# Start-up warm-up and split first weight load, rebalanced projection schedule across head pairs, router epsilon folded into the expert add, and split overflow-path waits

A Trainium2 kernel in raw Bass for eight cores, reviewed for correctness before it was run.

## The reference

~~~python
import numpy as np
import jax
import jax.numpy as jnp
def _softmax(x, axis=-1):
    return jax.nn.softmax(x, axis=axis)
def _gelu(x):
    return jax.nn.gelu(x, approximate=True)
def _silu(x):
    return jax.nn.silu(x)
def _sigmoid(x):
    return jax.nn.sigmoid(x)
def _layernorm(x, axis=-1, eps=1e-5):
    m = jnp.mean(x, axis=axis, keepdims=True)
    v = jnp.var(x, axis=axis, keepdims=True)
    return (x - m) / jnp.sqrt(v + eps)
def _scatter_add(tgt, idx, src, axis=0):
    return tgt.at[idx].add(src)
def _segment_sum(src, seg, n):
    return jax.ops.segment_sum(src, seg, n)
kernel_name = 'mk_seq_postln_d1_jaxref_1024_1cb6d5'
def setup_inputs(seed: int = 0):
    np.random.seed(seed)
    _w = jnp.asarray
    def _L0_attn_setup():
        import jax, jax.numpy as jnp
        import numpy as np
        NUM_HEADS = 16
        key = jax.random.key(seed)
        kx, kq, kk, kv = jax.random.split(key, 4)
        N, S, D = (2, 4096, 1024)
        scale = 1.0 / np.sqrt(D)
        x = jax.random.normal(kx, (N, S, D), dtype=jnp.float32)
        Wq = jax.random.normal(kq, (D, D), dtype=jnp.float32) * scale
        Wk = jax.random.normal(kk, (D, D), dtype=jnp.float32) * scale
        Wv = jax.random.normal(kv, (D, D), dtype=jnp.float32) * scale
        return {'x': x, 'Wq': Wq, 'Wk': Wk, 'Wv': Wv}
    _L0_attn_in = _L0_attn_setup()
    def _L0_ffn_setup():
        import jax, jax.numpy as jnp
        import numpy as np
        HIDDEN = 1024
        NUM_EXPERTS = 16
        TOP_K = 6
        EPS = 1e-10
        key = jax.random.key(seed)
        k1, k2, k3, k4 = jax.random.split(key, 4)
        tokens = jax.random.normal(k1, (4, 2048, HIDDEN), dtype=jnp.float32)
        bound = 1.0 / np.sqrt(HIDDEN)
        router_w = jax.random.uniform(k2, (NUM_EXPERTS, HIDDEN), jnp.float32, -bound, bound)
        router_b = jax.random.uniform(k3, (NUM_EXPERTS,), jnp.float32, -bound, bound)
        expert_w = jax.random.normal(k4, (NUM_EXPERTS, HIDDEN, HIDDEN), dtype=jnp.float32) / np.sqrt(HIDDEN)
        return {'tokens': tokens, 'router_w': router_w, 'router_b': router_b, 'expert_w': expert_w}
    _L0_ffn_in = _L0_ffn_setup()
    _d = {
        "L0_attn_x": _L0_attn_in["x"],
        "L0_attn_Wq": _L0_attn_in["Wq"],
        "L0_attn_Wk": _L0_attn_in["Wk"],
        "L0_attn_Wv": _L0_attn_in["Wv"],
        "L0_ffn_router_w": _L0_ffn_in["router_w"],
        "L0_ffn_router_b": _L0_ffn_in["router_b"],
        "L0_ffn_expert_w": _L0_ffn_in["expert_w"],
    }
    _x0 = _d["L0_attn_x"]
    _d["L0_attn_x"] = jax.random.normal(jax.random.fold_in(jax.random.key(seed), 1), (4, 4096, 1024), dtype=_x0.dtype)
    del _x0
    return _d
def reference(L0_attn_x, L0_attn_Wq, L0_attn_Wk, L0_attn_Wv, L0_ffn_router_w, L0_ffn_router_b, L0_ffn_expert_w):
    def _L0_attn_ref(x, Wq, Wk, Wv):
        import jax, jax.numpy as jnp
        import numpy as np
        NUM_HEADS = 16
        N, S, D = x.shape
        H = NUM_HEADS
        hd = D // H
        q = (x @ Wq.T).reshape(N, S, H, hd).transpose(0, 2, 1, 3)
        k = (x @ Wk.T).reshape(N, S, H, hd).transpose(0, 2, 1, 3)
        v = (x @ Wv.T).reshape(N, S, H, hd).transpose(0, 2, 1, 3)
        energy = jnp.einsum('nhqd,nhkd->nhqk', q, k)
        attn = jax.nn.softmax(energy / jnp.sqrt(jnp.float32(hd)), axis=3)
        out = jnp.einsum('nhql,nhld->nhqd', attn, v)
        return out.transpose(0, 2, 1, 3).reshape(N, S, D)
    def _L0_ffn_ref(tokens, router_w, router_b, expert_w):
        import jax, jax.numpy as jnp
        import numpy as np
        HIDDEN = 1024
        NUM_EXPERTS = 16
        TOP_K = 6
        EPS = 1e-10
        B, S, H = tokens.shape
        E = expert_w.shape[0]
        T = B * S
        logits = jnp.einsum('bsh,eh->bse', tokens, router_w) + router_b
        probs = jax.nn.softmax(logits, axis=-1)
        top_p, top_i = jax.lax.top_k(probs, TOP_K)
        top_p = top_p / (jnp.sum(top_p, axis=-1, keepdims=True) + EPS)
        x = tokens.reshape(T, H)
        flat_i = top_i.reshape(T, TOP_K)
        flat_p = top_p.reshape(T, TOP_K)
        gate = jnp.zeros((T, E), dtype=flat_p.dtype)
        gate = gate.at[jnp.arange(T)[:, None], flat_i].add(flat_p)
        acc = jnp.maximum(jnp.sum(gate, axis=-1), EPS)
        out = jnp.zeros_like(x)
        for e in range(E):
            out = out + x @ expert_w[e] * gate[:, e:e + 1]
        out = (out / acc[:, None]).reshape(B, S, H)
        out = out + EPS * jnp.sum(top_p, axis=-1, keepdims=True)
        return out
    x = L0_attn_x
    x = _layernorm(x + _L0_attn_ref(x, L0_attn_Wq, L0_attn_Wk, L0_attn_Wv), axis=-1)
    x = _layernorm(x + _L0_ffn_ref(x, L0_ffn_router_w, L0_ffn_router_b, L0_ffn_expert_w), axis=-1)
    return x
~~~

## The kernel before

This version passed the check below.

~~~python
import numpy as np
import ml_dtypes
import concourse.bass as bass
import concourse.mybir as mybir
from concourse.bass_utils import run_bass_kernel_spmd
dt = mybir.dt
AF = mybir.ActivationFunctionType
ALU = mybir.AluOpType
AX = mybir.AxisListType
BF16 = ml_dtypes.bfloat16
D = 1024
SQ = 4096
TOK = 2048
NE = 16
CH = 8
NPAIR = 8
NSEC = SQ // 512
NKC = SQ // 128
NQB = TOK // 256
NT = TOK // 128
WPB = NKC // 2
LEAD = 3
NWIN = NPAIR * NQB * WPB
EPS_LN = 1e-5
EPS_MOE = 1e-10
ABSENT = 256.0
SLOTS = 64
NPE = NE // 2
NU = NPE * NT
VW = 66
RING = 6
class Line:
    def __init__(self, sem):
        self.sem = sem
        self.n = 0
        self.fns = []
        self.passed = {}
    def do(self, fn):
        self.fns.append(fn)
    def tick(self, fn):
        self.n += 1
        self.fns.append(lambda e: fn(e).then_inc(self.sem, 1))
        return (self.sem, self.n)
    def wait(self, token):
        if token is None:
            return
        sem, v = token
        if self.passed.get(id(sem), 0) >= v:
            return
        self.passed[id(sem)] = v
        self.fns.append(lambda e: e.wait_ge(sem, v))
def build():
    nc = bass.Bass("TRN2", target_bir_lowering=False)
    d_xs = nc.dram_tensor("xs", [NSEC, 128, 4096], dt.float32, kind="ExternalInput").ap()
    d_xtm = nc.dram_tensor("xtm", [TOK, D], dt.float32, kind="ExternalInput").ap()
    d_wp = nc.dram_tensor("wp", [NPAIR, 128, 3072], dt.float32, kind="ExternalInput").ap()
    d_rw = nc.dram_tensor("rw", [128, CH * NE], dt.float32, kind="ExternalInput").ap()
    d_rb = nc.dram_tensor("rb", [128, 2 * NE], dt.float32, kind="ExternalInput").ap()
    d_ew = nc.dram_tensor("ew", [NE, 128, CH * D], dt.float32, kind="ExternalInput").ap()
    d_cb = nc.dram_tensor("cb", [128, 384], dt.bfloat16, kind="ExternalInput").ap()
    d_ci = nc.dram_tensor("ci", [128, 144], dt.float32, kind="ExternalInput").ap()
    d_y = nc.dram_tensor("y", [TOK, D], dt.float32, kind="ExternalOutput").ap()
    cms = []
    def alloc(name, shape, dtype, psum=False):
        cm = nc.psum_tensor(name, shape, dtype) if psum else nc.sbuf_tensor(name, shape, dtype)
        cms.append(cm)
        return cm.__enter__()
    def mksem(name):
        cm = nc.semaphore(name)
        cms.append(cm)
        return cm.__enter__()
    CB = alloc("s_CB", [128, 384], dt.bfloat16)
    CI = alloc("s_CI", [128, 144], dt.float32)
    idb, before, ones = CB[:, 0:128], CB[:, 128:256], CB[:, 256:384]
    rwb = alloc("s_rwb", [128, CH * NE], dt.bfloat16)
    rb2 = alloc("s_rb2", [128, 2 * NE], dt.float32)
    XT = alloc("s_XT", [128, NSEC * 4096], dt.bfloat16)
    ACC = alloc("s_ACC", [128, NT * D], dt.float32)
    KV = alloc("s_KV", [128, 2 * (SQ + NKC * 2 * VW + TOK)], dt.bfloat16)
    WP = alloc("s_WP", [128, 2 * 3072], dt.bfloat16)
    PR = alloc("s_PR", [128, RING * 1024], dt.bfloat16)
    X1B = alloc("s_X1B", [128, 2 * D], dt.bfloat16)
    OB = alloc("s_OB", [128, 264], dt.float32)
    TMP = alloc("s_TMP", [128, 256], dt.float32)
    RZ = alloc("s_RZ", [128, 4], dt.float32)
    GT = alloc("s_GT", [128, NT * NE], dt.float32)
    RK = alloc("s_RK", [128, NT * NE], dt.float32)
    CNT = alloc("s_CNT", [1, NT * NE], dt.float32)
    G3 = alloc("s_G3", [128, NT * NE * 3], dt.bfloat16)
    SB = alloc("s_SB", [128, 2 * NE], dt.bfloat16)
    GR = alloc("s_GR", [128, 2 * NE], dt.float32)
    GS = alloc("s_GS", [128, 4], dt.float32)
    OGS = alloc("s_OGS", [128, 1], dt.float32)
    FLG = alloc("s_FLG", [1, 2 * NPE], dt.int32)
    EP2 = alloc("s_EP2", [128, NT], dt.float32)
    ST = alloc("s_ST", [128, 12], dt.float32)
    MV = alloc("s_MV", [128, NT * 2], dt.float32)
    LV = alloc("s_LV", [128, NT], dt.float32)
    RS = alloc("s_RS", [128, NT], dt.float32)
    LG = alloc("s_LG", [128, 32], dt.float32)
    EX = alloc("s_EX", [128, 32], dt.float32)
    SL = alloc("s_SL", [128, 32], dt.float32)
    M8 = alloc("s_M8", [128, 16], dt.float32)
    SM = alloc("s_SM", [128, 20], dt.float32)
    PS = alloc("s_PS", [128, 4096], dt.float32, psum=True)
    def bank(i, w=512):
        return PS[:, i * 512: i * 512 + w]
    def kt_buf(c):
        return KV[:, (c % 2) * SQ: (c % 2 + 1) * SQ]
    VOFF = 2 * SQ
    VSZ = NKC * 2 * VW
    def v_buf(c):
        return KV[:, VOFF + (c % 2) * VSZ: VOFF + (c % 2 + 1) * VSZ]
    QOFF = VOFF + 2 * VSZ
    def q_buf(c):
        return KV[:, QOFF + (c % 2) * TOK: QOFF + (c % 2 + 1) * TOK]
    def w_buf(c, m):
        o = (c % 2) * 3072 + m * 1024
        return WP[:, o: o + 1024]
    def xsec(s):
        return XT[:, s * 4096: (s + 1) * 4096]
    def acc(t, lo=0, hi=D):
        return ACC[:, t * D + lo: t * D + hi]
    EWB = [XT[:, 16384:24576], XT[:, 24576:32768], KV[:, 0:8192], KV[:, 8192:16384]]
    gC = mksem("gC")
    gK = mksem("gK")
    gX = [mksem(f"gX{s}") for s in range(NSEC)]
    gW = [mksem("gW0"), mksem("gW1")]
    gE = [mksem(f"gE{i}") for i in range(4)]
    yA = [mksem(f"yA{i}") for i in range(NQB)]
    yO = mksem("yO")
    T = Line(mksem("tS"))
    V = Line(mksem("vS"))
    S = Line(mksem("sS"))
    G = Line(mksem("pS"))
    Y = Line(mksem("yS"))
    def load(line, dst, src, sem):
        line.do(lambda e: e.dma_start(out=dst, in_=src).then_inc(sem, 16))
    def vdrain():
        V.do(lambda v: v.drain())
    w_tok = {}
    x_tok = {}
    def load_w(c, gate=None):
        G.wait(gate)
        load(G, WP[:, (c % 2) * 3072: (c % 2 + 1) * 3072], d_wp[c], gW[c % 2])
        for m in range(3):
            w_tok[(c, m)] = (gW[c % 2], 16 * (c // 2 + 1))
    load(G, WP[:, 0:1024], d_wp[0][:, 0:1024], gK)
    w_tok[(0, 0)] = (gK, 16)
    for s in range(NSEC):
        load(G, xsec(s), d_xs[s], gX[s])
        x_tok[s] = (gX[s], 16)
        if s == 0:
            load(G, WP[:, 1024:3072], d_wp[0][:, 1024:3072], gW[0])
            w_tok[(0, 1)] = w_tok[(0, 2)] = (gW[0], 16)
    load_w(1)
    load(G, rwb[:, :], d_rw, gC)
    load(G, CB[:, :], d_cb, gC)
    load(G, CI[:, :], d_ci, gC)
    load(G, rb2[:, :], d_rb, gC)
    const_tok = (gC, 64)
    x0_tok = {}
    Y.wait(x_tok[NSEC - 2])
    for t in range(NT):
        load(Y, acc(t), d_xtm[t * 128:(t + 1) * 128, :], yA[t // 2])
        x0_tok[t // 2] = (yA[t // 2], 32)
    V.do(lambda v: v.memset(KV[:, VOFF:VOFF + 2 * VSZ], 1.0))
    vdrain()
    free = {b: [] for b in range(8)}
    fill_banks = [[7, 2, 3]]
    fu = [0]
    k_tok, q_tok, v_tok = {}, {}, {}
    unfinished = [False]
    def claim(b):
        for tok in free[b]:
            T.wait(tok)
    def fill_bank():
        b = fill_banks[0][fu[0] % len(fill_banks[0])]
        fu[0] += 1
        claim(b)
        return b
    def unit_kq(c, s, m):
        b = fill_bank()
        T.wait(w_tok[(c, m)])
        T.wait(x_tok[s])
        for dc in range(CH):
            def mm(t, dc=dc):
                return t.matmul(bank(b), w_buf(c, m)[:, dc * 128:(dc + 1) * 128],
                                xsec(s)[:, dc * 512:(dc + 1) * 512],
                                start=(dc == 0), stop=(dc == CH - 1))
            unfinished[0] = dc < CH - 1
            if dc < CH - 1:
                T.do(mm)
            else:
                done = T.tick(mm)
            if dc < CH - 1:
                yield 1
        V.wait(done)
        dst = (kt_buf(c) if m == 0 else q_buf(c))[:, s * 512:(s + 1) * 512]
        tok = V.tick(lambda v: v.tensor_copy(dst, bank(b)))
        free[b] = [tok]
        (k_tok if m == 0 else q_tok)[(c, s)] = tok
        yield 1
    def unit_v(c, s):
        b = fill_bank()
        T.wait(w_tok[(c, 2)])
        T.wait(x_tok[s])
        for tt in range(4):
            for dc in range(CH):
                def mm(t, dc=dc, tt=tt):
                    return t.matmul(
                        PS[:, b * 512 + tt * 128: b * 512 + (tt + 1) * 128],
                        xsec(s)[:, dc * 512 + tt * 128: dc * 512 + (tt + 1) * 128],
                        w_buf(c, 2)[:, dc * 128:(dc + 1) * 128],
                        start=(dc == 0), stop=(dc == CH - 1))
                if (tt, dc) != (3, CH - 1):
                    T.do(mm)
                else:
                    done = T.tick(mm)
                unfinished[0] = (tt, dc) != (3, CH - 1)
                if dc % 4 == 3 and unfinished[0]:
                    yield 1
        V.wait(done)
        dst = v_buf(c).rearrange("p (k h w) -> p k h w", h=2, w=VW)[:, s * 4:(s + 1) * 4, :, 0:64]
        src = bank(b).rearrange("p (k h w) -> p k h w", h=2, w=64)
        tok = V.tick(lambda v: v.tensor_copy(dst, src))
        free[b] = [tok]
        v_tok[(c, s)] = tok
        yield 1
    def run(unit):
        for _ in unit:
            pass
    act = {}
    pending = []
    def fill(steps):
        while steps > 0:
            if not pending:
                break
            if next(pending[0], None) is None:
                pending.pop(0)
                continue
            steps -= 1
            if not unfinished[0]:
                break
    def next_up(units):
        i = 1 if unfinished[0] else 0
        pending[i:i] = units
    def settle():
        while unfinished[0]:
            next(pending[0])
    def need(table, key):
        while key not in table:
            if next(pending[0], None) is None:
                pending.pop(0)
        return table[key]
    order = [(0, qb, 4 * s + 2 * k) for s in range(NSEC) for qb in range(LEAD) for k in range(2)]
    order += [(c, qb, 2 * w) for c in range(NPAIR) for qb in range(NQB) for w in range(WPB)
              if c > 0 or qb >= LEAD]
    NLEAD = LEAD * WPB
    def slot_of(n):
        return n % 2 if n < NLEAD + 2 else (n - NLEAD - 2) % 3
    def acc_bank(c, qb):
        return (6, 4, 5)[qb] if c == 0 and qb < LEAD else 6
    def scores(n):
        c, qb, kc = order[n]
        i = slot_of(n)
        claim(2 * i)
        claim(2 * i + 1)
        T.wait(need(k_tok, (c, kc // 4)))
        T.wait(need(q_tok, (c, qb // 2)))
        for k in range(2):
            for h in range(2):
                def mm(t, h=h, k=k):
                    rows = slice(h * 64, (h + 1) * 64)
                    o = (2 * i + h) * 512 + k * 256
                    return t.matmul(PS[:, o:o + 256],
                                    kt_buf(c)[rows, (kc + k) * 128:(kc + k + 1) * 128],
                                    q_buf(c)[rows, qb * 256:(qb + 1) * 256],
                                    start=True, stop=True, tile_position=(h * 64, 0))
                if (k, h) == (1, 1):
                    done = T.tick(mm)
                else:
                    T.do(mm)
        S.wait(done)
        act[n] = S.tick(lambda s: s.activation(
            PR[:, (n % RING) * 1024:(n % RING + 1) * 1024],
            PS[:, i * 1024:(i + 1) * 1024], AF.Exp, bias=-3.0, scale=0.125))
        free[2 * i] = free[2 * i + 1] = [act[n]]
    def values(n):
        c, qb, kc = order[n]
        T.wait(act[n])
        T.wait(need(v_tok, (c, kc // 4)))
        ab = acc_bank(c, qb)
        if kc == 0:
            claim(ab)
        for k in range(2):
            for h in range(2):
                for q in range(2):
                    def mm(t, h=h, q=q, k=k):
                        o = ab * 512 + (h * 2 + q) * VW
                        p = (n % RING) * 1024 + h * 512 + k * 256 + q * 128
                        v0 = ((kc + k) * 2 + h) * VW
                        return t.matmul(PS[:, o:o + 65], PR[:, p:p + 128],
                                        v_buf(c)[:, v0:v0 + 65],
                                        start=(kc + k == 0 and h == 0 and q == 0),
                                        stop=(kc + k == NKC - 1), skip_group_check=True)
                    if kc + k == NKC - 1 and h == 1 and q == 1:
                        epilogue(c, qb, T.tick(mm))
                    else:
                        T.do(mm)
    epi_tok = {}
    def epilogue(c, qb, done):
        ob = OB[:, :]
        vdrain()
        V.wait(done)
        ab = acc_bank(c, qb)
        tok = V.tick(lambda v: v.tensor_copy(
            ob.rearrange("p (g w) -> p g w", w=VW)[:, :, 0:65],
            bank(ab, 264).rearrange("p (g w) -> p g w", w=VW)[:, :, 0:65]))
        free[ab] = [tok]
        epi_tok[(c, qb)] = tok
        V.wait(x0_tok[qb])
        o = ob.rearrange("p (h q w) -> p h q w", h=2, w=VW)
        rz = RZ[:, :].rearrange("p (h q) -> p h q", h=2)
        tmp = TMP[:, :].rearrange("p (h q w) -> p h q w", h=2, w=64)
        a = ACC[:, qb * 2 * D:(qb + 1) * 2 * D].rearrange("p (q w) -> p q w", q=2)
        vdrain()
        V.do(lambda v: v.reciprocal(rz, o[:, :, :, 64]))
        vdrain()
        for h in range(2):
            V.do(lambda v, h=h: v.tensor_tensor(
                tmp[:, h], o[:, h, :, 0:64],
                rz[:, h].unsqueeze(2).to_broadcast([128, 2, 64]), ALU.mult))
        vdrain()
        for h in range(2):
            lo = (2 * c + h) * 64
            V.do(lambda v, h=h, lo=lo: v.tensor_tensor(
                a[:, :, lo:lo + 64], tmp[:, h], a[:, :, lo:lo + 64], ALU.add))
    xa_tok, x1_tok, x1t_tok, gate_tok, mv_tok, rs_tok = {}, {}, {}, {}, {}, {}
    def mv(t, k):
        return MV[:, t * 2 + k: t * 2 + k + 1]
    def stats(t):
        vdrain()
        for k in range(2):
            V.do(lambda v, k=k: v.bn_stats(ST[:, k * 6:(k + 1) * 6], acc(t, k * 512, (k + 1) * 512)))
        vdrain()
        mv_tok[t] = V.tick(lambda v: v.bn_aggr(MV[:, t * 2: t * 2 + 2], ST[:, :]))
    def rstd(t, n):
        S.wait(mv_tok[t + n - 1])
        var = MV[:, t * 2:(t + n) * 2].rearrange("p (i k) -> p i k", k=2)[:, :, 1]
        S.do(lambda s: s.activation(LV[:, t:t + n], var, AF.Ln, bias=eps_ap[:, :], scale=1.0))
        S.do(lambda s: s.drain())
        tok = S.tick(lambda s: s.activation(RS[:, t:t + n], LV[:, t:t + n], AF.Exp,
                                            bias=0.0, scale=-0.5))
        for i in range(n):
            rs_tok[t + i] = tok
    eps_ap = alloc("s_eps", [128, 1], dt.float32)
    V.do(lambda v: v.memset(eps_ap[:, :], EPS_LN))
    def x1b(t):
        return XT[:, t * D:(t + 1) * D]
    def x1t(t):
        return X1B[:, (t % 2) * D:(t % 2 + 1) * D]
    def normal1(t):
        V.wait(rs_tok[t])
        x1_tok[t] = V.tick(lambda v: v.tensor_scalar(x1b(t), acc(t), mv(t, 0), RS[:, t:t + 1],
                                                     ALU.subtract, ALU.mult))
        G.wait(x1_tok[t])
        xa_tok[t] = G.tick(lambda g: g.tensor_scalar(acc(t), acc(t), mv(t, 0), RS[:, t:t + 1],
                                                     ALU.subtract, ALU.mult))
    def turn1(t, half):
        T.wait(x1_tok[t])
        T.wait(const_tok)
        b = fill_bank()
        for cc in range(4):
            def mm(t_, cc=cc):
                d0 = (half * 4 + cc) * 128
                return t_.matmul(PS[:, b * 512 + cc * 128: b * 512 + (cc + 1) * 128],
                                 x1b(t)[:, d0:d0 + 128], idb, start=True, stop=True)
            if cc < 3:
                T.do(mm)
            else:
                done = T.tick(mm)
        unfinished[0] = False
        V.wait(done)
        dst = x1t(t)[:, half * 512:(half + 1) * 512]
        x1t_tok[t] = V.tick(lambda v: v.tensor_copy(dst, bank(b)))
        free[b] = [x1t_tok[t]]
        yield 1
    lg_tok = {}
    ex_tok = {}
    later = {}
    step = [0]
    def at(m, fn):
        later.setdefault(m, []).append(fn)
    def logits(qb):
        b = fill_bank()
        T.wait(x1t_tok[qb * 2 + 1])
        for i in range(2):
            t = qb * 2 + i
            for dc in range(CH):
                def mm(t_, t=t, i=i, dc=dc):
                    return t_.matmul(PS[:, b * 512 + i * NE: b * 512 + (i + 1) * NE],
                                     x1t(t)[:, dc * 128:(dc + 1) * 128],
                                     rwb[:, dc * NE:(dc + 1) * NE],
                                     start=(dc == 0), stop=(dc == CH - 1))
                if (i, dc) != (1, CH - 1):
                    T.do(mm)
                else:
                    done = T.tick(mm)
        V.wait(done)
        V.wait(const_tok)
        V.wait(gate_tok[qb - 1] if qb else None)
        assert qb == 0 or qb - 1 in gate_tok
        free[b] = [V.tick(lambda v: v.tensor_tensor(LG[:, :], bank(b, 2 * NE), rb2[:, :], ALU.add))]
        l3 = LG[:, :].rearrange("p (i e) -> p i e", i=2)
        vdrain()
        V.do(lambda v: v.reduce_max(SM[:, 0:2], l3, axis=AX.X))
        vdrain()
        lg_tok[qb] = V.tick(lambda v: v.tensor_tensor(
            l3, l3, SM[:, 0:2].unsqueeze(2).to_broadcast([128, 2, NE]), ALU.subtract))
        pieces = gating(qb)
        at(step[0] + 2, lambda: router_exp(qb))
        for k in range(2):
            at(step[0] + 3 + k, lambda: next(pieces))
        at(step[0] + 8, lambda: next_up([ranks(qb)]))
        yield 1
    def router_exp(qb):
        S.wait(lg_tok[qb])
        ex_tok[qb] = S.tick(lambda s: s.activation(EX[:, :], LG[:, :], AF.Exp, bias=0.0, scale=1.0))
    def gating(qb):
        V.wait(ex_tok[qb])
        e3 = EX[:, :].rearrange("p (i e) -> p i e", i=2)
        s3 = SL[:, :].rearrange("p (i e) -> p i e", i=2)
        m3 = M8[:, :].rearrange("p (i k) -> p i k", i=2)
        def sm(k):
            return SM[:, k * 2:(k + 1) * 2]
        def wide(ap):
            return ap.unsqueeze(2).to_broadcast([128, 2, NE])
        def step_on(fn):
            tok = G.tick(fn)
            G.wait(tok)
            return tok
        G.wait(rank_tok[qb - 1] if qb else None)
        V.do(lambda v: v.reduce_sum(sm(1), e3, axis=AX.X))
        for i in range(2):
            V.do(lambda v, i=i: v.max(M8[:, i * 8:(i + 1) * 8], EX[:, i * NE:(i + 1) * NE]))
        vdrain()
        V.do(lambda v: v.reciprocal(sm(2), sm(1)))
        V.do(lambda v: v.reduce_sum(sm(3), m3[:, :, 0:6], axis=AX.X))
        top = V.tick(lambda v: v.tensor_tensor(s3, e3, m3[:, :, 5:6].to_broadcast([128, 2, NE]),
                                               ALU.is_ge))
        vdrain()
        V.do(lambda v: v.tensor_tensor(sm(4), sm(3), sm(2), ALU.mult))
        vdrain()
        V.do(lambda v: v.tensor_scalar(sm(5), sm(4), EPS_MOE, None, ALU.add))
        vdrain()
        V.do(lambda v: v.reciprocal(sm(6), sm(5)))
        vdrain()
        yield
        V.do(lambda v: v.tensor_tensor(sm(7), sm(4), sm(6), ALU.mult))
        V.do(lambda v: v.tensor_tensor(sm(8), sm(2), sm(6), ALU.mult))
        vdrain()
        V.do(lambda v: v.tensor_scalar(EP2[:, qb * 2:(qb + 1) * 2], sm(7), EPS_MOE, None, ALU.mult))
        V.do(lambda v: v.tensor_scalar(sm(9), sm(7), EPS_MOE, None, ALU.max))
        vdrain()
        V.do(lambda v: v.reciprocal(sm(1), sm(9)))
        vdrain()
        scale = V.tick(lambda v: v.tensor_tensor(sm(3), sm(8), sm(1), ALU.mult))
        G.wait(top)
        G.wait(scale)
        G.do(lambda g: g.tensor_copy(SB[:, :], SL[:, :]))
        for i in range(2):
            e1 = EX[:, i * NE:(i + 1) * NE]
            step_on(lambda g, i=i, e1=e1: g.tensor_scalar(e1, e1, SM[:, 6 + i:7 + i], None, ALU.mult))
        g3 = GT[:, qb * 32:(qb + 1) * 32].rearrange("p (i e) -> p i e", i=2)
        step_on(lambda g: g.tensor_tensor(g3, s3, e3, ALU.mult))
        gt = GT[:, qb * 32:(qb + 1) * 32]
        parts = G3[:, qb * 96:(qb + 1) * 96].rearrange("p (e k) -> p e k", k=3)
        step_on(lambda g: g.tensor_copy(parts[:, :, 0], gt))
        step_on(lambda g: g.tensor_tensor(GR[:, :], gt, parts[:, :, 0], ALU.subtract))
        step_on(lambda g: g.tensor_copy(parts[:, :, 1], GR[:, :]))
        step_on(lambda g: g.tensor_tensor(GR[:, :], GR[:, :], parts[:, :, 1], ALU.subtract))
        gate_tok[qb] = step_on(lambda g: g.tensor_copy(parts[:, :, 2], GR[:, :]))
        yield
    rank_tok = {}
    def ranks(qb):
        T.wait(gate_tok[qb])
        b = fill_bank()
        T.do(lambda t: t.matmul(bank(b, 32), before, SB[:, :], start=True, stop=True))
        done = T.tick(lambda t: t.matmul(PS[:, b * 512 + 32:b * 512 + 64], ones, SB[:, :],
                                         start=True, stop=True))
        unfinished[0] = False
        V.wait(done)
        V.do(lambda v: v.scalar_tensor_tensor(RK[:, qb * 32:(qb + 1) * 32], SL[:, :], -ABSENT,
                                              bank(b, 32), ALU.mult, ALU.add))
        rank_tok[qb] = V.tick(lambda v: v.tensor_copy(
            CNT[:, qb * 32:(qb + 1) * 32], PS[0:1, b * 512 + 32:b * 512 + 64]))
        free[b] = [rank_tok[qb]]
        vdrain()
        if qb == NQB - 1:
            at(step[0] + 2, flags)
        yield 1
    e_tok, eps_tok = {}, {}
    p_tok, pt_tok, gs_tok, xs_tok, e_end, hi_tok, lo_tok, sc_tok = ({} for _ in range(8))
    YB, GB, OB2, MB = (0, 1, 2), 4, (3, 6), 7
    def load_e(e, gates=()):
        for gate in gates:
            G.wait(gate)
        load(G, EWB[e % 4], d_ew[e], gE[e % 4])
        e_tok[e] = (gE[e % 4], 16 * (e // 4 + 1))
    def put(u):
        return WP[:, 4096 + (u % 3) * 128: 4096 + (u % 3 + 1) * 128]
    def xs(u):
        return WP[:, (u % 3) * 1024:(u % 3 + 1) * 1024]
    def pts(u):
        return PR[:, 4096 + (u % 4) * 128: 4096 + (u % 4 + 1) * 128]
    def hi(u):
        return PR[:, (u % 2) * 1024:(u % 2 + 1) * 1024]
    def lo(u):
        return PR[:, 2048 + (u % 2) * 1024: 2048 + (u % 2 + 1) * 1024]
    OXS, OPUT, OPT = WP[:, 3072:4096], WP[:, 4480:4608], PR[:, 4608:4736]
    OX, OG3 = WP[:, 4608:5632], WP[:, 5632:5638]
    def put_op(v, dst, rank, first):
        return v.tensor_tensor(
            dst.rearrange("p (i s) -> p i s", i=2),
            CI[:, first:first + SLOTS].unsqueeze(1).to_broadcast([128, 2, SLOTS]),
            rank.unsqueeze(2).to_broadcast([128, 2, SLOTS]),
            ALU.is_equal)
    def turn_mms(gates, m):
        o = MB * 512
        mms = []
        for i in range(2):
            c = slice(i * 64, (i + 1) * 64)
            mms.append(lambda t_, c=c, i=i: t_.matmul(
                PS[c, o:o + 128], m[:, c], idb, start=True, stop=True, tile_position=(0, i * 64)))
        for i in range(2):
            c = slice(i * 64, (i + 1) * 64)
            mms.append(lambda t_, c=c, i=i: t_.matmul(
                PS[c, o + 128:o + 131], m[:, c], gates[:, i * 3:(i + 1) * 3], start=True, stop=True,
                tile_position=(0, i * 64)))
        return mms
    def gather_mms(x, m):
        mms = []
        for dc in range(CH):
            for i in range(2):
                def mm(t_, dc=dc, i=i):
                    o = GB * 512 + dc * 128
                    return t_.matmul(PS[i * 64:(i + 1) * 64, o:o + 128],
                                     x[:, dc * 128 + i * 64: dc * 128 + (i + 1) * 64], m,
                                     start=True, stop=True, tile_position=(0, i * 64))
                mms.append(mm)
        return mms
    def expert_mms(p, jh, b, x):
        mms = []
        for dc in range(CH):
            for i in range(2):
                def mm(t_, dc=dc, i=i):
                    w = EWB[(2 * p + i) % 4]
                    return t_.matmul(PS[i * 64:(i + 1) * 64, b * 512:(b + 1) * 512],
                                     x[:, dc * 128 + i * 64: dc * 128 + (i + 1) * 64],
                                     w[:, dc * D + jh * 512: dc * D + (jh + 1) * 512],
                                     start=(dc == 0), stop=(dc == CH - 1),
                                     tile_position=(0, i * 64))
                mms.append(mm)
        return mms
    def back_mms(jh, m, high, low):
        mms = []
        for k, y in enumerate((high, low)):
            for i in range(2):
                def mm(t_, k=k, y=y, i=i):
                    return t_.matmul(PS[i * 64:(i + 1) * 64, OB2[jh] * 512:(OB2[jh] + 1) * 512],
                                     m[:, i * 64:(i + 1) * 64], y[:, jh * 512:(jh + 1) * 512],
                                     start=(k == 0), stop=(k == 1), tile_position=(0, i * 64))
                mms.append(mm)
        return mms
    def all_mms(mms):
        for mm in mms[:-1]:
            T.do(mm)
        return T.tick(mms[-1])
    seq = ([(0, t) for t in range(12)] + [(1, t) for t in range(8)]
           + [(0, t) for t in range(12, NT)] + [(1, t) for t in range(8, NT)]
           + [(p, t) for p in range(2, NPE) for t in range(NT)])
    def place(u):
        p, t = seq[u]
        V.wait(rank_tok[t // 2])
        V.wait(const_tok)
        V.wait(xs_tok.get(u - 3))
        p_tok[u] = V.tick(lambda v: put_op(
            v, put(u), RK[:, t * NE + 2 * p: t * NE + 2 * p + 2], 0))
    def gather(u):
        p, t = seq[u]
        T.wait(p_tok[u])
        T.wait(gate_tok[t // 2])
        T.wait(const_tok)
        claim(MB)
        done = all_mms(turn_mms(G3[:, (t * NE + 2 * p) * 3:(t * NE + 2 * p + 2) * 3], put(u)))
        S.wait(done)
        S.wait(sc_tok.get((u - 4, 1)))
        pt_tok[u] = S.tick(lambda s: s.activation(pts(u), bank(MB, 128), AF.Copy, bias=0.0, scale=1.0))
        V.wait(pt_tok[u])
        V.wait(hi_tok.get((u - 4, 1)))
        gs_tok[u] = V.tick(lambda v: v.reduce_sum(
            GS[:, u % 4:u % 4 + 1], PS[:, MB * 512 + 128: MB * 512 + 131], axis=AX.X))
        free[MB] = [gs_tok[u]]
        claim(GB)
        claim(GB + 1)
        done = all_mms(gather_mms(x1b(t), put(u)))
        S.wait(done)
        S.wait(e_end.get(u - 3))
        xs_tok[u] = S.tick(lambda s: s.activation(xs(u), PS[:, GB * 512: GB * 512 + 1024], AF.Copy,
                                                  bias=0.0, scale=1.0))
        free[GB] = free[GB + 1] = [xs_tok[u]]
    def run_expert(u):
        p, t = seq[u]
        T.wait(xs_tok[u])
        T.wait(e_tok[2 * p])
        T.wait(e_tok[2 * p + 1])
        for jh in range(2):
            b = YB[(2 * u + jh) % 3]
            h = slice(jh * 512, (jh + 1) * 512)
            claim(b)
            done = e_end[u] = all_mms(expert_mms(p, jh, b, xs(u)))
            S.wait(done)
            S.wait(gs_tok[u])
            S.wait(sc_tok.get((u - 2, 1)))
            hi_tok[(u, jh)] = S.tick(lambda s, h=h, b=b: s.activation(
                hi(u)[:, h], bank(b), AF.Copy, bias=0.0, scale=GS[:, u % 4:u % 4 + 1]))
            V.wait(hi_tok[(u, jh)])
            V.wait(sc_tok.get((u - 2, 1)))
            lo_tok[(u, jh)] = V.tick(lambda v, h=h, b=b: v.scalar_tensor_tensor(
                lo(u)[:, h], bank(b), GS[:, u % 4:u % 4 + 1], hi(u)[:, h], ALU.mult, ALU.subtract))
            free[b] = [lo_tok[(u, jh)]]
    def put_back(u):
        p, t = seq[u]
        T.wait(pt_tok[u])
        for jh in range(2):
            T.wait(lo_tok[(u, jh)])
            claim(OB2[jh])
            sc_tok[(u, jh)] = all_mms(back_mms(jh, pts(u), hi(u), lo(u)))
            V.wait(sc_tok[(u, jh)])
            V.wait(xa_tok[t])
            V.wait(eps_tok.get(t))
            a = acc(t, jh * 512, (jh + 1) * 512)
            tok = V.tick(lambda v, a=a, jh=jh: v.tensor_tensor(a, bank(OB2[jh]), a, ALU.add))
            free[OB2[jh]] = [tok]
        if p == 0:
            S.wait(tok)
            eps_tok[t] = S.tick(lambda s: s.activation(acc(t), acc(t), AF.Identity,
                                                       bias=EP2[:, t:t + 1], scale=1.0))
    flag_tok = []
    def flags():
        cnt = CNT[:, :].rearrange("o (t p i) -> o p t i", t=NT, i=2)
        def row(ap):
            return ap.rearrange("o (p t) -> o p t", t=NT)
        mx, over, bits = TMP[0:1, 0:NU], OB[0:1, 0:NU], OB[0:1, NU:2 * NU]
        V.do(lambda v: v.tensor_reduce(row(mx), cnt, axis=AX.X, op=ALU.max))
        vdrain()
        V.do(lambda v: v.tensor_scalar(over, mx, SLOTS + 0.5, None, ALU.is_gt))
        vdrain()
        V.do(lambda v: v.reduce_sum(EX[0:1, 0:NPE], row(over), axis=AX.X))
        V.do(lambda v: v.tensor_tensor(
            row(bits), row(over), CI[0:1, 128:128 + NT].unsqueeze(1).to_broadcast([1, NPE, NT]),
            ALU.mult))
        vdrain()
        V.do(lambda v: v.reduce_sum(EX[0:1, NPE:2 * NPE], row(bits), axis=AX.X))
        vdrain()
        flag_tok.append(V.tick(lambda v: v.tensor_copy(FLG[:, :], EX[0:1, 0:2 * NPE])))
    oT, oV, oS, oG, oC, oE, oP, oA = (
        mksem(n) for n in ("oT", "oV", "oS", "oG", "oC", "oE", "oP", "oA"))
    V.do(lambda v: v.sem_inc(oP, 1))
    V.do(lambda v: v.sem_inc(oA, 1))
    many_reg, tile_reg = {}, {}
    def spill(p, u):
        h0, l0 = hi(u + 1), lo(u + 1)
        latest = {}
        for sem, v in ([tok for b in range(8) for tok in free[b]] + [e_tok[2 * p], e_tok[2 * p + 1]]):
            latest[id(sem)] = (sem, max(v, latest.get(id(sem), (sem, 0))[1]))
        ready = list(latest.values())
        back = sc_tok[(u - 1, 1)]
        for line in (T, V, S, G):
            line.wait(flag_tok[0])
        def many(e):
            if id(e) not in many_reg:
                many_reg[id(e)] = e.alloc_register(f"many{len(many_reg)}")
            e.reg_load(many_reg[id(e)], FLG[0:1, p:p + 1])
            return many_reg[id(e)]
        def tiles(e, work):
            if id(e) not in tile_reg:
                k = len(tile_reg)
                tile_reg[id(e)] = (e.alloc_register(f"tiles{k}"), e.alloc_register(f"tile{k}"))
            word, part = tile_reg[id(e)]
            e.reg_load(word, FLG[0:1, NPE + p:NPE + p + 1])
            def among(t0, t1):
                e.reg_alu(part, word, (1 << t1) - (1 << t0), ALU.bitwise_and)
                with e.If_ne(part, 0):
                    if t1 - t0 == 1:
                        work(e, t0)
                    else:
                        among(t0, (t0 + t1) // 2)
                        among((t0 + t1) // 2, t1)
            among(0, NT // 2)
            among(NT // 2, NT)
        def gpsimd(e):
            n = many(e)
            with e.If_ne(n, 0):
                tiles(e, take_tile)
        def take_tile(e, t):
            e.tensor_copy(OX, x1b(t))
            e.tensor_copy(OG3, G3[:, (t * NE + 2 * p) * 3:(t * NE + 2 * p + 2) * 3])
            for i in range(2):
                col = t * NE + 2 * p + i
                ins = e.tensor_scalar(OPUT[:, i * SLOTS:(i + 1) * SLOTS], CI[:, SLOTS:2 * SLOTS],
                                      RK[:, col:col + 1], None, ALU.is_equal)
            ins.then_inc(oG, 1)
            e.wait_ge(oC, 1)
            e.sem_clear(oC)
        def tensor(e):
            n = many(e)
            with e.If_ne(n, 0):
                for sem, v in ready:
                    e.wait_ge(sem, v)
                with e.Fori(0, n):
                    e.wait_ge(oP, 1)
                    e.sem_clear(oP)
                    e.wait_ge(oG, 1)
                    e.sem_clear(oG)
                    for mm in gather_mms(OX, OPUT) + turn_mms(OG3, OPUT):
                        ins = mm(e)
                    ins.then_inc(oT, 1)
                    e.wait_ge(oS, 1)
                    e.sem_inc(oC, 1)
                    for jh in range(2):
                        for mm in expert_mms(p, jh, YB[jh], OXS):
                            ins = mm(e)
                        ins.then_inc(oT, 1)
                    for jh in range(2):
                        e.wait_ge(oV, 2 + jh)
                        for mm in back_mms(jh, OPT, h0, l0):
                            ins = mm(e)
                        ins.then_inc(oT, 1)
                    e.sem_inc(oE, 1)
        def vector(e):
            n = many(e)
            with e.If_ne(n, 0):
                tiles(e, one_tile)
        def one_tile(e, t):
            e.wait_ge(oS, 1)
            e.reduce_sum(OGS[:, :], PS[:, MB * 512 + 128: MB * 512 + 131],
                         axis=AX.X).then_inc(oV, 1)
            for jh in range(2):
                e.wait_ge(oS, 2 + jh)
                h = slice(jh * 512, (jh + 1) * 512)
                e.scalar_tensor_tensor(l0[:, h], bank(YB[jh]), OGS[:, :], h0[:, h],
                                       ALU.mult, ALU.subtract).then_inc(oV, 1)
            for jh in range(2):
                e.wait_ge(oT, 4 + jh)
                a = acc(t, jh * 512, (jh + 1) * 512)
                e.tensor_tensor(a, bank(OB2[jh]), a, ALU.add)
            e.drain()
            e.wait_ge(oE, 2)
            for sem in (oT, oV, oS, oE):
                e.sem_clear(sem)
            e.sem_inc(oP, 1)
            e.sem_inc(oA, 1)
        def scalar(e):
            n = many(e)
            with e.If_ne(n, 0):
                e.wait_ge(*back)
                with e.Fori(0, n):
                    e.activation(LG[0:1, 0:1], EX[0:1, 0:1], AF.Copy, bias=0.0, scale=1.0)
                    e.wait_ge(oA, 1)
                    e.sem_clear(oA)
                    e.wait_ge(oT, 1)
                    e.activation(OXS, PS[:, GB * 512: GB * 512 + 1024], AF.Copy, bias=0.0, scale=1.0)
                    e.activation(OPT, bank(MB, 128), AF.Copy, bias=0.0, scale=1.0).then_inc(oS, 1)
                    e.wait_ge(oV, 1)
                    for jh in range(2):
                        e.wait_ge(oT, 2 + jh)
                        h = slice(jh * 512, (jh + 1) * 512)
                        e.activation(h0[:, h], bank(YB[jh]), AF.Copy, bias=0.0,
                                     scale=OGS[:, :]).then_inc(oS, 1)
                    e.sem_inc(oE, 1)
        G.do(gpsimd)
        T.do(tensor)
        V.do(vector)
        S.do(scalar)
        added = V.tick(lambda v: v.drain())
        for b in OB2:
            free[b] = free[b] + [added]
    def normal2(t):
        line = G if t < NT - 2 else V
        line.wait(rs_tok[t])
        Y.wait(line.tick(lambda e: e.tensor_scalar(acc(t), acc(t), mv(t, 0), RS[:, t:t + 1],
                                                   ALU.subtract, ALU.mult)))
        load(Y, d_y[t * 128:(t + 1) * 128, :], acc(t), yO)
    def proj_units(c):
        return [u for s in range(NSEC) for u in
                ([unit_kq(c, s, 0), unit_v(c, s)] + ([unit_kq(c, s, 1)] if s < NQB // 2 else []))]
    per_pair = NQB * WPB
    last0 = (NPAIR - 1) * per_pair
    for qb in range(NQB):
        base = (last0 + (qb + 1) * WPB) // 2 + 2
        for i in range(2):
            t = qb * 2 + i
            at(base + i, lambda t=t: stats(t))
            at(base + 4 + i, lambda t=t: normal1(t))
        at(base + 3, lambda qb=qb: rstd(qb * 2, 2))
        at(base + 7, lambda qb=qb: pending.extend(
            [turn1(qb * 2 + i, half) for i in range(2) for half in range(2)] + [logits(qb)]))
    pending.extend([unit_kq(0, 0, 0), unit_kq(0, 0, 1), unit_v(0, 0), unit_kq(0, 1, 0),
                    unit_v(0, 1), unit_kq(0, 1, 1)])
    pending.extend(u for s in range(2, NSEC) for u in (unit_kq(0, s, 0), unit_v(0, s)))
    pending.extend(unit_kq(0, s, 1) for s in range(2, NQB // 2))
    for _ in range(3):
        run(pending.pop(0))
    fill_banks[0] = [7]
    todo = []
    for m in range(NWIN // 2):
        step[0] = m
        n = 2 * m
        c = n // per_pair
        r = n % per_pair
        if n == NLEAD:
            pending.extend(proj_units(1))
        if r == 4 and 0 < c < NPAIR - 1:
            pending.extend(proj_units(c + 1))
        for k in range(2):
            scores(n + k)
            todo.append(n + k)
        ended = False
        while todo and todo[0] <= n - 2:
            c_, qb_, kc_ = order[todo[0]]
            if ended and kc_ == 0:
                break
            ended = kc_ == NKC - 2
            values(todo.pop(0))
        fill(8 if n < NLEAD else 4 if c == 0 else 3)
        if m == NWIN // 2 - 4:
            for u in range(3):
                place(u)
        for fn in later.pop(m, []):
            fn()
        if r == per_pair // 2 and c + 2 < NPAIR:
            assert (c, NSEC - 1) in v_tok and (c, NQB // 2 - 1) in q_tok
            load_w(c + 2, (T.sem, T.n))
        if n == last0 - 2:
            while pending:
                run(pending.pop(0))
            load_e(0, [(T.sem, T.n)])
            load_e(1)
    gather(0)
    while todo:
        values(todo.pop(0))
    att_end = (T.sem, T.n)
    load_e(2, [att_end])
    load_e(3)
    settle()
    gather(1)
    at_end = {p: max(u for u in range(NU) if seq[u][0] == p) for p in range(NPE)}
    for u in range(NU):
        p, t = seq[u]
        run_expert(u)
        if u + 2 < NU:
            gather(u + 2)
        if u + 3 < NU:
            place(u + 3)
        if p == NPE - 1 and t > 1:
            stats(t - 2)
        if u > 0:
            put_back(u - 1)
        if p == NPE - 1 and t > 2:
            rstd(t - 3, 1)
            normal2(t - 3)
        for k in range(2):
            step[0] = NWIN // 2 + 2 * u + k
            for fn in later.pop(step[0], []):
                fn()
        if pending:
            run(pending.pop(0))
        if u == at_end[p] and p < NPE - 1:
            spill(p, u)
            if p == NPE - 2:
                spill(p + 1, u)
        for q in range(NPE - 2):
            if u == at_end[q] + 1:
                for i in range(2):
                    load_e(2 * q + 4 + i, [e_end[u]])
    put_back(NU - 1)
    for t in (NT - 3, NT - 2, NT - 1):
        if t > NT - 3:
            stats(t)
        rstd(t, 1)
        normal2(t)
    Y.wait((yO, 16 * NT))
    G.wait((yO, 16 * NT))
    with nc.Block() as block:
        @block.sync
        def _(e):
            for fn in Y.fns:
                fn(e)
        @block.gpsimd
        def _(e):
            for fn in G.fns:
                fn(e)
        @block.tensor
        def _(e):
            for fn in T.fns:
                fn(e)
        @block.vector
        def _(e):
            for fn in V.fns:
                fn(e)
        @block.scalar
        def _(e):
            for fn in S.fns:
                fn(e)
    for cm in cms[::-1]:
        cm.__exit__(None, None, None)
    return nc
_NC = None
def kernel(L0_attn_x, L0_attn_Wq, L0_attn_Wk, L0_attn_Wv,
           L0_ffn_router_w, L0_ffn_router_b, L0_ffn_expert_w):
    global _NC
    x = np.ascontiguousarray(np.asarray(L0_attn_x, dtype=np.float32))
    def by_pair(w):
        wt = np.asarray(w, np.float32).T.reshape(CH, 128, NPAIR, 128)
        return wt.transpose(2, 1, 0, 3)
    wp = np.ascontiguousarray(np.stack(
        [by_pair(L0_attn_Wk), by_pair(L0_attn_Wq), by_pair(L0_attn_Wv)], axis=2
    ).reshape(NPAIR, 128, 3072))
    rw = np.ascontiguousarray(np.asarray(L0_ffn_router_w, np.float32).T.reshape(
        CH, 128, NE).transpose(1, 0, 2).reshape(128, CH * NE))
    rb = np.ascontiguousarray(np.broadcast_to(
        np.tile(np.asarray(L0_ffn_router_b, np.float32), 2), (128, 2 * NE)))
    ew = np.ascontiguousarray(np.asarray(L0_ffn_expert_w, np.float32).reshape(
        NE, CH, 128, D).transpose(0, 2, 1, 3).reshape(NE, 128, CH * D))
    cb = np.concatenate([np.eye(128), np.triu(np.ones((128, 128)), 1), np.ones((128, 128))],
                        axis=1).astype(BF16)
    ci = np.ascontiguousarray(np.broadcast_to(np.concatenate(
        [np.arange(128) - ABSENT, 2.0 ** np.arange(NT)]).astype(np.float32), (128, 144)))
    in_maps = []
    for core in range(8):
        n, h = core // 2, core % 2
        own = x[n, h * TOK:(h + 1) * TOK]
        other = x[n, (1 - h) * TOK:(2 - h) * TOK]
        xa = np.concatenate([own, other], axis=0).reshape(NSEC, 512, CH, 128)
        in_maps.append({
            "xs": np.ascontiguousarray(xa.transpose(0, 3, 2, 1).reshape(NSEC, 128, 4096)),
            "xtm": np.ascontiguousarray(own),
            "wp": wp, "rw": rw, "rb": rb, "ew": ew, "cb": cb, "ci": ci,
        })
    if _NC is None:
        _NC = build()
    res = run_bass_kernel_spmd(_NC, in_maps, core_ids=list(range(8)))
    out = np.concatenate([r["y"] for r in res.results], axis=0)
    return out.reshape(4, SQ, D)
~~~

## The change

The change trims idle time on the tensor engine. Zero matmuls keep the array busy while the first loads arrive, and the first query weights get their own DMA and semaphore. Part of the query projection of pairs 1 to 5 moves into the pair that uses it, and pair 1's projections start eight windows earlier, so filler work is spread more evenly. The router's epsilon term is folded into the first expert add on the vector engine, and the overflow path starts its gather before the expert and output banks are free.

~~~diff
--- before.py
+++ after.py
@@ -19,8 +19,9 @@
 NQB = TOK // 256
 NT = TOK // 128
 WPB = NKC // 2
 LEAD = 3
+WARM = 42
 NWIN = NPAIR * NQB * WPB
 EPS_LN = 1e-5
 EPS_MOE = 1e-10
 ABSENT = 256.0
@@ -123,8 +124,9 @@
         return ACC[:, t * D + lo: t * D + hi]
     EWB = [XT[:, 16384:24576], XT[:, 24576:32768], KV[:, 0:8192], KV[:, 8192:16384]]
     gC = mksem("gC")
     gK = mksem("gK")
+    gQ = mksem("gQ")
     gX = [mksem(f"gX{s}") for s in range(NSEC)]
     gW = [mksem("gW0"), mksem("gW1")]
     gE = [mksem(f"gE{i}") for i in range(4)]
     yA = [mksem(f"yA{i}") for i in range(NQB)]
@@ -150,10 +152,12 @@
     for s in range(NSEC):
         load(G, xsec(s), d_xs[s], gX[s])
         x_tok[s] = (gX[s], 16)
         if s == 0:
-            load(G, WP[:, 1024:3072], d_wp[0][:, 1024:3072], gW[0])
-            w_tok[(0, 1)] = w_tok[(0, 2)] = (gW[0], 16)
+            load(G, WP[:, 1024:2048], d_wp[0][:, 1024:2048], gQ)
+            w_tok[(0, 1)] = (gQ, 16)
+            load(G, WP[:, 2048:3072], d_wp[0][:, 2048:3072], gW[0])
+            w_tok[(0, 2)] = (gW[0], 16)
     load_w(1)
     load(G, rwb[:, :], d_rw, gC)
     load(G, CB[:, :], d_cb, gC)
     load(G, CI[:, :], d_ci, gC)
@@ -163,8 +167,11 @@
     Y.wait(x_tok[NSEC - 2])
     for t in range(NT):
         load(Y, acc(t), d_xtm[t * 128:(t + 1) * 128, :], yA[t // 2])
         x0_tok[t // 2] = (yA[t // 2], 32)
+    T.wait(V.tick(lambda v: v.memset(PR[:, 0:512], 0.0)))
+    for _ in range(WARM):
+        T.do(lambda t: t.matmul(PS[:, 0:512], PR[:, 0:128], PR[:, 0:512], start=True, stop=True))
     V.do(lambda v: v.memset(KV[:, VOFF:VOFF + 2 * VSZ], 1.0))
     vdrain()
     free = {b: [] for b in range(8)}
     fill_banks = [[7, 2, 3]]
@@ -256,8 +263,9 @@
     order = [(0, qb, 4 * s + 2 * k) for s in range(NSEC) for qb in range(LEAD) for k in range(2)]
     order += [(c, qb, 2 * w) for c in range(NPAIR) for qb in range(NQB) for w in range(WPB)
               if c > 0 or qb >= LEAD]
     NLEAD = LEAD * WPB
+    EARLY = NLEAD - 8
     def slot_of(n):
         return n % 2 if n < NLEAD + 2 else (n - NLEAD - 2) % 3
     def acc_bank(c, qb):
         return (6, 4, 5)[qb] if c == 0 and qb < LEAD else 6
@@ -499,9 +507,9 @@
         vdrain()
         if qb == NQB - 1:
             at(step[0] + 2, flags)
         yield 1
-    e_tok, eps_tok = {}, {}
+    e_tok = {}
     p_tok, pt_tok, gs_tok, xs_tok, e_end, hi_tok, lo_tok, sc_tok = ({} for _ in range(8))
     YB, GB, OB2, MB = (0, 1, 2), 4, (3, 6), 7
     def load_e(e, gates=()):
         for gate in gates:
@@ -638,16 +646,15 @@
             claim(OB2[jh])
             sc_tok[(u, jh)] = all_mms(back_mms(jh, pts(u), hi(u), lo(u)))
             V.wait(sc_tok[(u, jh)])
             V.wait(xa_tok[t])
-            V.wait(eps_tok.get(t))
             a = acc(t, jh * 512, (jh + 1) * 512)
-            tok = V.tick(lambda v, a=a, jh=jh: v.tensor_tensor(a, bank(OB2[jh]), a, ALU.add))
+            if p == 0:
+                tok = V.tick(lambda v, a=a, jh=jh: v.scalar_tensor_tensor(
+                    a, bank(OB2[jh]), EP2[:, t:t + 1], a, ALU.add, ALU.add))
+            else:
+                tok = V.tick(lambda v, a=a, jh=jh: v.tensor_tensor(a, bank(OB2[jh]), a, ALU.add))
             free[OB2[jh]] = [tok]
-        if p == 0:
-            S.wait(tok)
-            eps_tok[t] = S.tick(lambda s: s.activation(acc(t), acc(t), AF.Identity,
-                                                       bias=EP2[:, t:t + 1], scale=1.0))
     flag_tok = []
     def flags():
         cnt = CNT[:, :].rearrange("o (t p i) -> o p t i", t=NT, i=2)
         def row(ap):
@@ -671,12 +678,16 @@
     V.do(lambda v: v.sem_inc(oA, 1))
     many_reg, tile_reg = {}, {}
     def spill(p, u):
         h0, l0 = hi(u + 1), lo(u + 1)
-        latest = {}
-        for sem, v in ([tok for b in range(8) for tok in free[b]] + [e_tok[2 * p], e_tok[2 * p + 1]]):
-            latest[id(sem)] = (sem, max(v, latest.get(id(sem), (sem, 0))[1]))
-        ready = list(latest.values())
+        def newest(tokens):
+            latest = {}
+            for sem, v in tokens:
+                latest[id(sem)] = (sem, max(v, latest.get(id(sem), (sem, 0))[1]))
+            return list(latest.values())
+        to_gather = newest(tok for b in (GB, GB + 1, MB) for tok in free[b])
+        to_run = newest([tok for b in YB + OB2 for tok in free[b]]
+                        + [e_tok[2 * p], e_tok[2 * p + 1]])
         back = sc_tok[(u - 1, 1)]
         for line in (T, V, S, G):
             line.wait(flag_tok[0])
         def many(e):
@@ -716,9 +727,9 @@
             e.sem_clear(oC)
         def tensor(e):
             n = many(e)
             with e.If_ne(n, 0):
-                for sem, v in ready:
+                for sem, v in to_gather:
                     e.wait_ge(sem, v)
                 with e.Fori(0, n):
                     e.wait_ge(oP, 1)
                     e.sem_clear(oP)
@@ -726,8 +737,10 @@
                     e.sem_clear(oG)
                     for mm in gather_mms(OX, OPUT) + turn_mms(OG3, OPUT):
                         ins = mm(e)
                     ins.then_inc(oT, 1)
+                    for sem, v in to_run:
+                        e.wait_ge(sem, v)
                     e.wait_ge(oS, 1)
                     e.sem_inc(oC, 1)
                     for jh in range(2):
                         for mm in expert_mms(p, jh, YB[jh], OXS):
@@ -792,11 +805,15 @@
         line.wait(rs_tok[t])
         Y.wait(line.tick(lambda e: e.tensor_scalar(acc(t), acc(t), mv(t, 0), RS[:, t:t + 1],
                                                    ALU.subtract, ALU.mult)))
         load(Y, d_y[t * 128:(t + 1) * 128, :], acc(t), yO)
+    NQS = NQB // 2
+    AHEAD = (1, 2, 2, 3, 3, 4, 4)
     def proj_units(c):
-        return [u for s in range(NSEC) for u in
-                ([unit_kq(c, s, 0), unit_v(c, s)] + ([unit_kq(c, s, 1)] if s < NQB // 2 else []))]
+        own = range(AHEAD[c - 1], NQS) if c else ()
+        return ([unit_kq(c, s, 1) for s in own]
+                + [u for s in range(NSEC) for u in (unit_kq(c + 1, s, 0), unit_v(c + 1, s))]
+                + [unit_kq(c + 1, s, 1) for s in range(AHEAD[c])])
     per_pair = NQB * WPB
     last0 = (NPAIR - 1) * per_pair
     for qb in range(NQB):
         base = (last0 + (qb + 1) * WPB) // 2 + 2
@@ -819,12 +836,12 @@
         step[0] = m
         n = 2 * m
         c = n // per_pair
         r = n % per_pair
-        if n == NLEAD:
-            pending.extend(proj_units(1))
+        if n == EARLY:
+            pending.extend(proj_units(0))
         if r == 4 and 0 < c < NPAIR - 1:
-            pending.extend(proj_units(c + 1))
+            pending.extend(proj_units(c))
         for k in range(2):
             scores(n + k)
             todo.append(n + k)
         ended = False
@@ -833,16 +850,16 @@
             if ended and kc_ == 0:
                 break
             ended = kc_ == NKC - 2
             values(todo.pop(0))
-        fill(8 if n < NLEAD else 4 if c == 0 else 3)
+        fill(8 if n < EARLY else 4 if c == 0 and m % 5 < 2 else 3)
         if m == NWIN // 2 - 4:
             for u in range(3):
                 place(u)
         for fn in later.pop(m, []):
             fn()
         if r == per_pair // 2 and c + 2 < NPAIR:
-            assert (c, NSEC - 1) in v_tok and (c, NQB // 2 - 1) in q_tok
+            assert (c, NSEC - 1) in v_tok and (c, NQS - 1) in q_tok
             load_w(c + 2, (T.sem, T.n))
         if n == last0 - 2:
             while pending:
                 run(pending.pop(0))
~~~

## The check

The check is the build for the chip, then a run in the instruction-level simulator with its race detector on. The run must end, and the outputs must be finite and agree with the reference within bounds. The ways it can end:

A. it passes
B. a data race: two accesses to the same memory (SBUF, PSUM or DRAM) that nothing orders, a PSUM bank conflict among them
C. a semaphore race: a wait that different increments can meet, or an increment or clear that is not ordered with a wait and can change what the wait sees
D. deadlock or hang: instructions wait on each other for ever, whether the build finds the cycle, the simulator stops, or the run times out
E. NaN or inf turns up in an output or on the way
F. wrong values: finite, but they differ from the reference by more than the check allows
G. a read of memory that was never written or still holds another tile's data, or an access out of bounds
H. the build refuses the kernel: no space, an operand or instruction that the hardware rules do not allow, or a check of the builder such as low-precision accumulation
I. the chip stops the program with an error

## The review, before the run

**Weight buffers under the new schedule (highest risk).** `load_w(c + 2)` overwrites `w_buf(c)` at r = 64 of pair c, and query units of pair c now run inside pair c.
- They are first in `proj_units(c)`, appended at r = 4. There are at most three, at 8 steps each.
- `fill(3)` takes 3+3+2 steps per unit, so pair 1's own queries end by m = 74. The load is issued at m = 96.
- The assertion on `(c, NQS - 1) in q_tok` guards this. The gate `(T.sem, T.n)` covers the units' ticks.

**Coverage of query sections.** `AHEAD` gives own ranges 1–3, 2–3, 2–3, 3, 3 and none for pairs 1–6.
- Pair 7 gets no `proj_units(7)`, but `AHEAD[6]` = 4 supplies all four sections.
- Totals are 17+21+20+21+20+21+20 = 140 units, which is 7 × 20.
- Before r = 4 a pair needs only section 0, and `AHEAD` is at least 1, so `need` cannot run off an empty list.

**Fill budget.** Pair 0's own units are exhausted by about m = 15.
- From m = 20 the pattern 4,4,3,3,3 finishes two units per five calls, so 17 units end at m = 61. Pair 1 starts at m = 64.
- A 21-unit pair takes 63 calls, for example m = 66–128. That leaves one query section finishing at r = 0 of the next pair, before it is needed.
- Pair 6 ends at m = 445, before `load_e(0)` reuses XT at m = 447.

**K, V and Q reuse.** Units for pair c+1 overwrite pair c−1's buffers from r = 4. The last `values` of pair c−1 is emitted at r = 2. Each V copy waits on a T tick that follows those reads. Own-query copies touch columns disjoint from those being read. Starting pair 1 at n = 40 writes only parity-1 buffers through bank 7.

**Warm-up.** V zeroes `PR[:, 0:512]` and T waits on that tick, so nothing uninitialised is read. Bank 0 is next written by T itself. The first exp write to PR waits on scores(0), which T issues after all 42 matmuls. The Trainium skill's TensorE page says matmuls complete in program order. Each warm matmul opens and closes its own group and writes one bank.

**Semaphores.** `gQ` gets one 16-step load and one threshold. `gW[0]` still reaches 16 from the value weights and 32 from `load_w(2)`. About 39 semaphores are used, of the 256 on the core, of which some are reserved.

**Folded epsilon.** `scalar_tensor_tensor(a, bank, EP2, a, ADD, ADD)` computes (bank + eps) + acc on both halves, once per tile, at p = 0.
- The form matches the existing `lo` instruction: one PSUM input, one SBUF input and a pointer scalar.
- V wrote and drained EP2 in `gating`, before `ranks` and `place`.
- G's write of acc is covered by `V.wait(xa_tok[t])`.
- With the S step gone, successive V adds on one tile stay ordered. T claims `OB2[jh]` on the previous add's tick, and V waits for the new `sc_tok`. Adds to the same tile are at least eight units apart.
- The `t` in the lambda is local to each `put_back` call.

**Overflow path (least trusted).** Gather and turn write banks 4, 5 and 7. `to_gather` holds `xs_tok` and `gs_tok` for those, and `gs_tok` already follows `pt_tok`.
- Expert and return matmuls use banks 0, 1, 3 and 6. `to_run` precedes them and includes both expert loads.
- Repeating these waits inside `Fori` is harmless because the counters only grow.
- Every awaited tick is emitted before the spill on V or S, or by an earlier G load, so there is no cycle.
- The clears of oT, oV, oS and oE still wait for `oE >= 2`, after T's last wait of the trip.
- `h0` is guarded by `back`, and `l0` by S's later increments.

**Numerics.** Only the association of a 1e-10 term changes.

Chances: A 91%, B 3%, C 1%, D 2%, E 0.5%, F 1%, G 0.5%, H 0.8%, I 0.2%.
Forecast: A.

## The result

The version passed the check. It also gave the right result on a Trainium2 chip.

## Which parts matter

Each of these was run through the same check:

- the change without its part at lines 154 to 167 (from `load(G, WP[:, 1024:3072], d_wp[0][:, 1024:3072], gW[0])`) of the kernel before: passed the check

## Why

The check passed, and the output was also right on a Trainium2 chip. The run with lines 154 to 167 left as before also passed. Those lines hold the split weight load and the place of the warm-up, so the rest of the change does not depend on either.

**Split load.** The query weights go to `gQ` and the value weights to `gW[0]`, one load each at the start. `gW[0]` therefore stands at 16 until `load_w(2)`, whose token is `16 * (c // 2 + 1)` = 32. Had both loads kept `gW[0]`, the start alone would have brought it to 32. Pair 2 could then have passed its wait before its weights landed (not run).

**Warm-up.** `T.wait(V.tick(lambda v: v.memset(PR[:, 0:512], 0.0)))` covers exactly the columns that the matmuls read. T itself next writes bank 0. The first exp into `PR` waits on the tick of `scores(0)`, which T issues after the 42 matmuls. A memset of only 128 columns would have left T reading unwritten bytes (not run).

**Query units moved into their own pair.** They read `w_buf(c)`, which `load_w(c + 2, (T.sem, T.n))` overwrites.
- A unit has 8 steps, and `fill` stops at a unit's end, so `fill(3)` spends 3+3+2 on each.
- Pair 1 gets its list at m = 66. Its three own units come first and end at m = 74. The overwrite is issued at m = 96, behind a gate on T's count.
- The assertion on `(c, NQS - 1) in q_tok` would stop the build if the units came too late.
- The lists hold 17+21+20+21+20+21+20 = 140 units, seven pairs of 20. Pair 7 gets no list of its own, so `AHEAD[6]` must be 4. With 3, `need` would empty `pending` without finding section 3 and the build would fail (not run).

**K and V reuse.** Copies for pair c+1 overwrite pair c−1's buffers from r = 4. Pair c−1's last `values` is emitted at r = 2, and each copy waits on a later T tick. Pair 1, now started at n = 40, writes the other half of each double buffer.

**Epsilon in the add.** A tile's `EP2` is written on V and drained in `gating`, before V reaches any `place` of that tile; for the last tiles that is after the first `place` calls. The new `scalar_tensor_tensor` has one PSUM input, one SBUF input and a pointer scalar, the form that `lo` already used. The Trainium skill's PSUM page allows one PSUM tensor input and does not count pointer scalars.

Removing `eps_tok` removes S as a writer of `acc(t)` in `put_back`. Successive adds to one tile are ordered through `claim(OB2[jh])` on T and then `V.wait(sc_tok[(u, jh)])`. Dropping the S step but leaving `EP2` out of the add would lose only a term near 1e-10, which the bounds might not notice (not run).

**Split waits in `spill`.** The gather and the turn write banks 4, 5 and 7, and `to_gather` takes the free tokens of `GB`, `GB + 1` and `MB`. The expert and return matmuls write banks 0, 1, 3 and 6. `to_run` covers these, and both expert loads, ahead of the first expert matmul. Leaving `MB` out of the first list would let T write bank 7 while V could still be reducing its three gate columns (not run).

**Not settled.** No run shows whether any tile exceeded 64 slots, so the bodies under `If_ne` may not have run. The schedule, the epsilon and the split waits were not tested singly. No timing is shown.

## On a chip

The output was right on the chip, so for this run little is left open about its values, but nothing shown says that the overflow branch ran there. The Trainium skill's TensorE page ties the array's clock to recent activity over a free-running window, so whether 42 zero matmuls bridge the wait for the first loads is a timing question that neither result answers.

## The review in hindsight

The forecast was right. The deciding steps were counts rather than impressions. The review turned `fill(3)` into "3+3+2 steps per unit", placed pair 1's own queries at m = 74 against a weight overwrite at m = 96, and summed the lists to 140 = 7 × 20. That closed the largest change, the query units that now read `w_buf(c)` inside their own pair.

For the removed `eps_tok` it did not stop at "same engine, so in order". It followed the chain from the earlier add's tick through T's claim of `OB2[jh]` to V's wait on `sc_tok`. For the overflow path it matched each bank that the matmuls write to the token list that waits for it.

It named the overflow path as least trusted, which was sound. That is the one region where a pass may prove nothing, because its bodies run only if a tile overflows. The review's argument there stands on reading alone, and it did not say that a pass might never exercise it.

## What to carry to other kernels

When a load is split in two, count each semaphore's total against every later threshold on it. The Trainium skill's DMA page warns that two transfers in flight on one semaphore can meet a wait early. When work moves later in a schedule, count its last step against the overwrite of its inputs, check that the overwrite also waits at run time for that step to finish, and keep a build-time assertion there as this kernel does. When a step on another engine is removed, find the chain that now orders the accesses on either side of it; when one wait list is split, match each part to the banks written after it.
